# A change to a kernel

A Trainium2 kernel in Tile for eight cores. Each change is traced through the code before it is run; then its result is given, and at the end why.

## The inputs

From the reference program:

~~~python
kernel_name = 'mk_sandwich_d1_jaxref_r8_d1a82f'
~~~

The reference program's inputs, by name, type and shape, before any split over the cores:

~~~text
L0_attn_x: bfloat16 [8, 512, 128]
L0_attn_Wq: bfloat16 [128, 128]
L0_attn_Wk1: bfloat16 [128, 128]
L0_attn_Wk2: bfloat16 [128, 128]
L0_attn_Wv: bfloat16 [128, 128]
L0_attn_Wo: bfloat16 [128, 128]
L0_attn_lambda_logit: bfloat16 [16]
L0_ffn_gate_w: bfloat16 [8, 128]
L0_ffn_w1: bfloat16 [8, 128, 352]
L0_ffn_w2: bfloat16 [8, 352, 128]
L0_ffn_w3: bfloat16 [8, 128, 352]
L0_ffn_sw1: bfloat16 [128, 192]
L0_ffn_sw2: bfloat16 [192, 128]
L0_ffn_sw3: bfloat16 [128, 192]
~~~

## The kernel

This version passes the check below. Lines that stand in the diff are not repeated here, as marked.

~~~python
import ml_dtypes
import numpy as np
import concourse.bass as bass
from concourse import mybir
from concourse.libnrt import PhysicalAddress, get_dma_mask_from_physical, logical_to_physical_core_id
BF = mybir.dt.bfloat16
F32 = mybir.dt.float32
I32 = mybir.dt.int32
ACT = mybir.ActivationFunctionType
ALU = mybir.AluOpType
B, T, D, H, HD = 8, 512, 128, 16, 8
NT = T // 128
NE, EH, SH = 8, 352, 192
SCALE = HD ** -0.5
EPS = 1e-5
ZLOW, ZHIGH = 1e-13, 1e13
def input_shard_spec():
    return {"L0_attn_x": (("core_a", "core_b", "hbm"), None, None)}
def _constants():
    ident = np.eye(128, dtype=np.float32)
    sel = np.zeros((128, 4, 128), np.float32)
    for i in range(4):
        for g in range(4):
            for d in range(HD):
                sel[(4 * i + g) * HD + d, g, 32 * i + d] = 1
    bias = np.zeros((128, 2), np.float32)
    bias[np.arange(4) * 32 + 8, 0] = 1
    bias[np.arange(4) * 32 + 9, 1] = 1
    return np.concatenate([ident, sel.reshape(128, 512), bias], 1).astype(ml_dtypes.bfloat16)
def kernel(tc, ins, outs):
    nc = tc.nc
    out = outs[0]
    x = ins["L0_attn_x"]
    w = {k: ins["L0_attn_" + k] for k in ("Wq", "Wk1", "Wk2", "Wv", "Wo")}
    lamx = ins["L0_attn_lambda_logit"]
    f = {k: ins["L0_ffn_" + k] for k in ("gate_w", "w1", "w2", "w3", "sw1", "sw2", "sw3")}
    cdram = nc.inline_tensor(_constants(), name="own_consts")
    with (
        tc.sbuf_pool(name="c", bufs=1) as C,
        tc.sbuf_pool(name="s", bufs=3) as SM,
        tc.sbuf_pool(name="d", bufs=2) as W2,
        tc.sbuf_pool(name="m", bufs=4) as W3,
        tc.psum_pool(name="big", bufs=2) as PB,
        tc.psum_pool(name="misc", bufs=2) as PM,
        tc.psum_pool(name="one", bufs=2) as PO,
    ):
        xs = C.tile([128, NT, D], BF, name="xs")
        cst = C.tile([128, 642], BF, name="cst")
        wn = {k: C.tile([128, 128], BF, name="wn_" + k) for k in w}
        lam = C.tile([128, H], BF, name="lam_in")
        gwn = C.tile([NE, 128], BF, name="gwn")
        xr = x[0].rearrange("(t p) d -> p t d", p=128)
        nc.sync.dma_start(out=xs[:], in_=xr)
        nc.scalar.dma_start(out=cst[:], in_=cdram[:, :])
        nc.sync.dma_start(out=wn["Wq"][:], in_=w["Wq"][:, :])
        nc.gpsimd.dma_start(out=wn["Wk1"][:], in_=w["Wk1"][:, :])
        nc.sync.dma_start(out=wn["Wk2"][:], in_=w["Wk2"][:, :])
        nc.scalar.dma_start(out=wn["Wv"][:], in_=w["Wv"][:, :])
        nc.sync.dma_start(out=lam[:], in_=lamx[:].partition_broadcast(128))
        nc.sync.dma_start(out=wn["Wo"][:], in_=w["Wo"][:, :])
        last_small = nc.sync.dma_start(out=gwn[:], in_=f["gate_w"][:, :])
        w1 = C.tile([128, NE, EH], BF, name="w1")
        w3 = C.tile([128, NE, EH], BF, name="w3")
        w2 = C.tile([128, NE, 3, 128], BF, name="w2")
        sw1 = C.tile([128, 256], BF, name="sw1")
        sw3 = C.tile([128, 256], BF, name="sw3")
        sw2 = C.tile([128, 2, 128], BF, name="sw2")
        def load_experts():
            nc.gpsimd.memset(sw1[:, SH:], 0.0)
            nc.gpsimd.memset(sw3[:, SH:], 0.0)
            nc.gpsimd.memset(sw2[64:128, 1, :], 0.0)
            nc.sync.dma_start(out=w1[:], in_=f["w1"].rearrange("e d f -> d e f"))
            nc.sync.dma_start(out=w3[:], in_=f["w3"].rearrange("e d f -> d e f"))
            nc.sync.dma_start(out=sw1[:, :SH], in_=f["sw1"][:, :])
            nc.sync.dma_start(out=sw3[:, :SH], in_=f["sw3"][:, :])
            for c in range(2):
                nc.sync.dma_start(out=w2[:, :, c, :],
                                  in_=f["w2"][:, c * 128:(c + 1) * 128, :].rearrange("e p d -> p e d"))
            nc.sync.dma_start(out=w2[0:96, :, 2, :], in_=f["w2"][:, 256:352, :].rearrange("e p d -> p e d"))
            nc.sync.dma_start(out=sw2[:, 0, :], in_=f["sw2"][0:128, :])
            nc.sync.dma_start(out=sw2[0:64, 1, :], in_=f["sw2"][128:192, :])
            nc.sync.dma_start(out=every[:, :, :], in_=x[:, :, :].to_broadcast([B - 1, T, D]))
        ident = cst[:, 0:128]
        sel = cst[:, 128:640]
        nhalf = C.tile([128, NT], F32, name="nhalf")
        nc.gpsimd.memset(nhalf[:], -0.5)
        ones = C.tile([128, 1], BF, name="ones")
        nc.gpsimd.memset(ones[:], 1.0)
# ... lines 89 to 95 stand in the diff
        nc.scalar.activation(warm[:], warm[:], ACT.Exp)
        def rstd(var, n, tag):
            v = SM.tile([128, n], F32, name="v_" + tag)
            nc.vector.tensor_scalar(v[:], var, EPS, None, ALU.add)
            r = SM.tile([128, n], F32, name="r_" + tag)
            nc.gpsimd.tensor_tensor(r[:], v[:], nhalf[:, 0:n], ALU.pow)
            return r
        def stats(src, tag):
            st = SM.tile([128, 6], F32, name="st_" + tag)
            nc.vector.bn_stats(st[:], src)
            mv = SM.tile([128, 2], F32, name="mv_" + tag)
            nc.vector.bn_aggr(mv[:], st[:])
            return mv, rstd(mv[:, 1:2], 1, tag)
        wt = {}
        for n, k in enumerate(("Wq", "Wk1", "Wk2")):
            ps = PB.tile([128, 512], F32, name="big")
            nc.tensor.matmul(ps[:], lhsT=wn[k][:], rhs=sel, start=True, stop=True)
            wt[k] = C.tile([128, 4, 128], BF, name="wt_" + k)
            nc.scalar.copy(wt[k][:].rearrange("p g c -> p (g c)"), ps[:])
        mv1 = C.tile([128, NT, 2], F32, name="mv1")
        for t in range(NT):
            st = SM.tile([128, 6], F32, name="st1")
            nc.vector.bn_stats(st[:], xs[:, t, :])
            nc.vector.bn_aggr(mv1[:, t, :], st[:])
        r1 = rstd(mv1[:, :, 1], NT, "x")
        xn = C.tile([128, NT, D], BF, name="xn")
        xT_ps = PM.tile([128, NT, 128], BF, name="misc")
        for t in range(NT):
            nc.vector.tensor_scalar(xn[:, t, :], xs[:, t, :], mv1[:, t, 0:1], r1[:, t:t + 1], ALU.subtract, ALU.mult)
            nc.tensor.transpose(xT_ps[:, t, :], xn[:, t, :], ident)
        xT = C.tile([128, T], BF, name="xT")
        for n in range(2):
            (nc.vector.tensor_copy, nc.scalar.copy)[n](
                xT[:, n * 256:(n + 1) * 256], xT_ps[:, 2 * n:2 * n + 2].rearrange("p t q -> p (t q)"))
        kb = C.tile([128, 2], F32, name="kbias")
# ... lines 131 to 137 stand in the diff
            for _ in range(count):
                k, g = order.pop(0)
                pool = next(banks)
                ps = pool.tile([128, 512], F32, name="misc" if pool is PM else "OM")
                nc.tensor.matmul(ps[:], lhsT=wt[("Wq", "Wk1", "Wk2")[k]][:, g, :], rhs=xT[:], start=True, stop=True)
                if k == 0:
                    nc.vector.tensor_copy(QT[:, g, :], ps[:])
                elif k == 1 and g < 2:
                    nc.scalar.activation(KT[0][:, g, :], ps[:], ACT.Identity, bias=kb[:, 0:1])
                else:
                    nc.vector.tensor_scalar(KT[k - 1][:, g, :], ps[:], kb[:, k - 1:k], None, ALU.add)
# ... lines 149 to 161 stand in the diff
            nc.vector.tensor_scalar(lamb[:], lamt[:], 0.5, 0.5, ALU.mult, ALU.add)
            ps = PM.tile([128, 128], BF, name="misc")
            nc.tensor.transpose(ps[:], wn["Wo"][:], ident)
            st = SM.tile([128, 6], F32, name="st_w")
# ... lines 166 to 175 stand in the diff
        pairs = {1: (0, 3), 0: (1, 2)}
        pair_of = {j: p for p, js in pairs.items() for j in js}
        NG = {4: 1, 3: 1, 2: 2, 1: 4}
        E = {j: [C.tile([128, 4, 4, (j + 1) * 128], BF, name=f"E{j}{t}") for t in range(2)] for j in range(NT)}
        OM = {}
        rbs = {}
        xfT = {}
        combs = {}
        def scores(j, i0, g0, t):
            nk, ng = j + 1, NG[j + 1]
            S = PB.tile([128, 2, 512], F32, name="big")
            for s in range(ng):
                for k in range(nk):
                    for b in range(2):
                        i, g = i0 + b, g0 + s
                        nc.tensor.matmul(
                            S[:, b, (s * nk + k) * 128:(s * nk + k + 1) * 128],
                            lhsT=KT[t][32 * i:32 * i + 32, g, k * 128:(k + 1) * 128],
                            rhs=QT[32 * i:32 * i + 32, g, j * 128:(j + 1) * 128],
                            start=True, stop=True)
            last_exp[0] = nc.scalar.activation(
                E[j][t][:, i0:i0 + 2, g0:g0 + ng, :],
                S[:, :, 0:ng * nk * 128].rearrange("p b (s k) -> p b s k", s=ng),
                ACT.Exp, scale=SCALE)
            dg = E[j][t][:, i0:i0 + 2, g0:g0 + ng, j * 128:nk * 128]
            nc.gpsimd.affine_select(
                out=dg, in_=dg, pattern=[[0, 2], [0, ng], [1, 128]], compare_op=ALU.is_ge,
                fill=0.0, base=0, channel_multiplier=-1)
        def values_of(j, i0, g0, t):
            nk, ng = j + 1, NG[j + 1]
            if g0 == 0 and t == 0:
                OM[j, i0] = PO.tile([128, 2, 8, HD + 1], F32, name="OM")
            O = OM[j, i0]
            for b in range(2):
                for s in range(ng):
                    i, g = i0 + b, g0 + s
                    h = 4 * i + g
                    for k in range(nk):
                        nc.tensor.matmul(
                            O[:, t, h - 4 * i0, :], lhsT=E[j][t][:, i, g, k * 128:(k + 1) * 128],
                            rhs=V[:, k, h, :], start=k == 0, stop=k == j)
        Osb = C.tile([128, NT, 2, H, HD + 1], F32, name="Osb")
        MSb = C.tile([128, NT, H], F32, name="MSb")
        MS = {}
        def drain(j, i0):
            nc.scalar.copy(Osb[:, j, :, 4 * i0:4 * i0 + 8, :], OM[j, i0][:])
        def drain_sums(j, i0):
            nc.scalar.copy(MSb[:, j, 4 * i0:4 * i0 + 8], MS[j, i0][:])
        def ratio(j, i0):
            O = Osb[:, j]
            if i0 == 0:
                rbs[j] = C.tile([128, H], BF, name=f"rb{j}")
            hs = slice(4 * i0, 4 * i0 + 8)
            rz = SM.tile([128, 8], F32, name="rz")
            nc.vector.reciprocal(rz[:], O[:, 1, hs, HD])
            rl = SM.tile([128, 8], F32, name="rl")
            nc.vector.tensor_tensor(rl[:], O[:, 0, hs, HD], rz[:], ALU.mult)
            nc.vector.tensor_tensor(rbs[j][:, hs], rl[:], lamb[:, hs], ALU.mult)
        def spread(j, i0):
            rb = rbs[j]
            Rs = W2.tile([128, 8, 128], BF, name="Rs")
            out = []
            for b in range(2):
                R = PM.tile([128, 4, 128], F32, name="misc")
                for g in range(4):
# ... lines 241 to 251 stand in the diff
            nk = j + 1
            Ms[j, i] = W3.tile([128, 4, nk, 128], BF, name="M")
            e2 = E[j][1][:, i].rearrange("p g (k q) -> p g k q", k=nk)
            nc.vector.tensor_tensor(Ms[j, i][:], e2, R.unsqueeze(2).to_broadcast([128, 4, nk, 128]), ALU.mult)
        def maxima(j, i):
            M = Ms[j, i]
            nc.vector.tensor_tensor(M[:], M[:], E[j][0][:, i].rearrange("p g (k q) -> p g k q", k=j + 1), ALU.max)
        def sums(j, i):
            M = Ms[j, i]
            i0 = i & 2
            if i == i0:
                MS[j, i0] = PM.tile([128, 8], F32, name="misc")
            for g in range(4):
                h = 4 * (i - i0) + g
                for k in range(j + 1):
                    nc.tensor.matmul(MS[j, i0][:, h:h + 1], lhsT=M[:, g, k], rhs=ones[:],
                                     start=k == 0, stop=k == j)
        n2s, dds, yTs, xfTs, combs, xes, Ys = {}, {}, {}, {}, {}, {}, {}
# ... lines 270 to 277 stand in the diff
            nc.vector.tensor_tensor(n2s[p][:, pairs[p].index(j)], O[:, 0, :, 0:HD], n1[:, :, 0:HD], ALU.subtract)
            bb = SM.tile([128, H], F32, name="bb")
            nc.vector.tensor_tensor(bb[:], O[:, 0, :, HD], n1[:, :, HD], ALU.add)
            cc = SM.tile([128, H], F32, name="cc")
            nc.vector.scalar_tensor_tensor(cc[:], MSb[:, j], 2.0, bb[:], ALU.mult, ALU.subtract)
# ... lines 283 to 427 stand in the diff
                nc.vector.tensor_tensor(mine[:, j, :], yn[:], x1[:, j, :], ALU.add)
        flag = C.tile([1, 1], I32, name="flag")
        def judge():
            z = Osb[:, :, :, :, HD]
            hi = SM.tile([128, 1], F32, name="hi")
            nc.vector.tensor_reduce(hi[:], z, mybir.AxisListType.XYZ, ALU.max)
            lo = SM.tile([128, 1], F32, name="lo")
            nc.vector.tensor_reduce(lo[:], z, mybir.AxisListType.XYZ, ALU.min)
            low = SM.tile([128, 1], F32, name="low")
            nc.vector.tensor_scalar(low[:], lo[:], ZLOW, None, ALU.is_lt)
            bad = SM.tile([128, 1], BF, name="bad")
            nc.vector.scalar_tensor_tensor(bad[:], hi[:], ZHIGH, low[:], ALU.is_gt, ALU.add)
            ps = PM.tile([128, 1], F32, name="misc")
            nc.tensor.matmul(ps[0:1, :], lhsT=bad[:], rhs=ones[:], start=True, stop=True)
            nc.vector.tensor_copy(flag[:], ps[0:1, :])
        def row_maxima(j):
            nk = j + 1
            stage = C.tile([128, 4, 128], BF, name="stage")
            nc.vector.memset(stage[:], 0.0)
            for i in range(4):
                for g in range(4):
                    for t in range(2):
                        ps = PM.tile([128, 512], F32, name="misc")
                        nc.tensor.matmul(ps[:, 0:nk * 128], lhsT=QT[32 * i:32 * i + 32, g, j * 128:(j + 1) * 128],
                                         rhs=KT[t][32 * i:32 * i + 32, g, 0:nk * 128], start=True, stop=True)
                        sr = SM.tile([128, 512], F32, name="sr")
                        nc.vector.tensor_copy(sr[:, 0:nk * 128], ps[:, 0:nk * 128])
                        dg = sr[:, j * 128:nk * 128]
                        nc.gpsimd.affine_select(out=dg, in_=dg, pattern=[[-1, 128]], compare_op=ALU.is_ge,
                                                fill=-3e38, base=0, channel_multiplier=1)
                        m = SM.tile([128, 1], F32, name="rowmax")
                        nc.vector.tensor_reduce(m[:], sr[:, 0:nk * 128], mybir.AxisListType.X, ALU.max)
                        r = 32 * i + 8 + t
                        nc.vector.tensor_scalar(stage[:, g, r:r + 1], m[:], -1.0, None, ALU.mult)
            ps = PM.tile([128, 4, 128], F32, name="misc")
            for g in range(4):
# ... lines 464 to 469 stand in the diff
            OM.clear()
            for j in reversed(range(NT)):
                row_maxima(j)
                for i0 in (0, 2):
                    for g0 in range(0, 4, NG[j + 1]):
                        for t in range(2):
                            scores(j, i0, g0, t)
                            values_of(j, i0, g0, t)
                    drain(j, i0)
                    ratio(j, i0)
                    for b, r in enumerate(spread(j, i0)):
                        scale(j, i0 + b, r)
                        maxima(j, i0 + b)
                        sums(j, i0 + b)
                    drain_sums(j, i0)
# ... lines 485 to 496 stand in the diff
                finish(p)
        units = [(j, i0, g0, t) for j, i0 in ((3, 0), (3, 2), (0, 0), (0, 2), (2, 0), (2, 2), (1, 0), (1, 2))
                 for g0 in range(0, 4, NG[j + 1]) for t in range(2)]
        NU = len(units)
        LAG = 3
        due = {}
        def at(n, fn, *args):
            due.setdefault(n, []).append((fn, args))
        Rs = {}
        def spread_to(j, i0):
            for b, r in enumerate(spread(j, i0)):
                Rs[j, i0 + b] = r
        def scale_by(j, i):
            scale(j, i, Rs[j, i])
# ... lines 511 to 518 stand in the diff
            (1, 2): (44, 45, 45, (46, 46), (46, 46), (47, 47), 48),
        }
        for (j, i0), v in halves.items():
            at(v[0], drain, j, i0)
            at(v[1], ratio, j, i0)
        for (j, i0), (_, _, b_, c, d, e, s) in halves.items():
            at(b_, spread_to, j, i0)
            for b in range(2):
                at(c[b], scale_by, j, i0 + b)
                at(d[b], maxima, j, i0 + b)
                at(e[b], sums, j, i0 + b)
            at(s, drain_sums, j, i0)
        av = {}
        for u in range(NU):
            s = u + LAG if u < 40 else (43, 43, 44, 44)[u - 40]
            av.setdefault(s, []).append(u)
# ... lines 535 to 558 stand in the diff
            project(4)
            n = 0
            while n < NU or due:
                if n < NU:
                    scores(*units[n])
                if n == 1:
                    values()
                if n == 0:
                    load_experts()
                project(start.get(n, 0))
                if n == 5:
                    small_weights()
                for u in av.get(n, ()):
                    values_of(*units[u])
                for fn, args in due.pop(n, []):
                    fn(*args)
                n += 1
        unsafe = nc.values_load(flag[0:1, 0:1], engines=[mybir.EngineType.PE, mybir.EngineType.DVE,
                                                         mybir.EngineType.Activation, mybir.EngineType.Pool],
                                min_val=0, max_val=256,
                                skip_runtime_bounds_check_because="a count of at most 2 for each of 128 partitions")
        with tc.If(unsafe > 0, preferred_fallthrough_block=False):
            redo()
        with tc.collective(replica_groups=[list(range(8))], shared_outs=[every[:]], sems=1) as cc:
            (recv,) = cc.sems
            for arm in tc.SwitchCoreId([mybir.EngineType.Pool], n=128):
                rank = arm.logical % 8
                phys = [logical_to_physical_core_id(arm.logical - rank + r, arm.node_id_4) for r in range(8)]
                masks = [get_dma_mask_from_physical(p, phys[0]) for p in phys]
                if rank == 0:
                    cc.wait_entry_barrier(synchronizes=[every[:]])
                    cc.wait_inc(recv, sum(bin(m).count("1") for m in masks[1:]), acquire=[every[:]])
                else:
                    pa = PhysicalAddress.from_phys(phys[0], node_id=arm.node_id_4)
                    cc.remote_dma(
                        every[rank - 1].rearrange("(t p) d -> p t d", p=128), mine[:],
                        remote_sem=recv, pid=pa.pnc, routing_id=pa.rid, dma_engine_mask=masks[rank])
        nc.sync.dma_start(out=out[0].rearrange("(t p) d -> p t d", p=128), in_=mine[:])
        nc.sync.dma_start(out=out[1:8], in_=every[:, :, :])
~~~

## The check

Each version is built for the chip and then run in the instruction-level simulator with its race detector on. The run must end, and the outputs must be finite and agree with the reference within bounds. A version can fail by a data race, a semaphore race, a deadlock, NaN or inf, wrong values, a read of memory that it has not written, or a refusal by the build. The simulator fills memory that was never written with NaN and refuses most reads of bytes that still belong to an earlier tile. Tile gives a tile its slot at its first write; tiles of one tag take their slots in the order in which the code first writes them, while other ready work may be reordered; a deadlock over slots is found when the kernel is built.

## Change 1, to the kernel above

~~~diff
--- before.py
+++ after.py
@@ -89,7 +89,7 @@
         V = C.tile([128, NT, H, HD + 1], BF, name="V")
         nc.gpsimd.memset(V[:, :, :, HD:HD + 1], 1.0)
         every = nc.dram_tensor("every_rows", [B - 1, T, D], BF)
-        zrow = C.tile([1, 256], BF, name="zrow")
+        zrow = C.tile([1, 384], BF, name="zrow")
         nc.gpsimd.memset(zrow[:], 0.0)
         warm = C.tile([128, 1], F32, name="warm")
         nc.gpsimd.memset(warm[:], 0.0)
@@ -131,7 +131,7 @@
         nc.vector.tensor_copy(kb[:], cst[:, 640:642])
         QT = C.tile([128, 4, T], BF, name="QT")
         KT = [C.tile([128, 4, T], BF, name=f"KT{t}") for t in range(2)]
-        wvo = C.tile([128, 2, 128], BF, name="wvo")
+        wv = C.tile([128, 128], BF, name="wv")
         order = [(k, g) for g in range(4) for k in range(3)]
         banks = iter([PM, PM, PO, PO, PM, PM, PO, PM, PM, PO, PM, PM])
         def project(count):
@@ -149,13 +149,15 @@
         def values():
             ps = PM.tile([128, 128], BF, name="misc")
             nc.tensor.transpose(ps[:], wn["Wv"][:], ident)
-            nc.vector.tensor_copy(wvo[:, 0, :], ps[:])
+            nc.vector.tensor_copy(wv[:], ps[:])
             ps = PM.tile([128, NT, 128], F32, name="misc")
             for t in range(NT):
-                nc.tensor.matmul(ps[:, t], lhsT=xT[:, t * 128:(t + 1) * 128], rhs=wvo[:, 0, :], start=True, stop=True)
+                nc.tensor.matmul(ps[:, t], lhsT=xT[:, t * 128:(t + 1) * 128], rhs=wv[:], start=True, stop=True)
             nc.vector.tensor_copy(V[:, :, :, 0:HD], ps[:].rearrange("p t (h d) -> p t h d", d=HD))
         lamb = C.tile([128, H], F32, name="lamb")
         gwT = C.tile([128, NE], BF, name="gwT")
+        wo = C.tile([128, 128 + NE], BF, name="wo")
+        xg = C.tile([128, NT, NE], F32, name="xg")
         def small_weights():
             lamt = C.tile([128, H], F32, name="lamt")
             nc.scalar.activation(lamt[:], lam[:], ACT.Tanh, scale=0.5)
@@ -166,10 +168,24 @@
             nc.vector.bn_stats(st[:], ps[:])
             mv = SM.tile([128, 2], F32, name="mv_w")
             nc.vector.bn_aggr(mv[:], st[:])
-            nc.vector.tensor_scalar(wvo[:, 1, :], ps[:], mv[:, 0:1], None, ALU.subtract)
+            nc.vector.tensor_scalar(wo[:, 0:128], ps[:], mv[:, 0:1], None, ALU.subtract)
+            st = SM.tile([NE, 6], F32, name="st_g")
+            nc.vector.bn_stats(st[:], gwn[:])
+            mv = SM.tile([NE, 2], F32, name="mv_g")
+            nc.vector.bn_aggr(mv[:], st[:])
+            gwc = C.tile([NE, 128], BF, name="gwc")
+            nc.vector.tensor_scalar(gwc[:], gwn[:], mv[:, 0:1], None, ALU.subtract)
             ps = PM.tile([128, NE], BF, name="misc")
-            nc.tensor.transpose(ps[:], gwn[:], cst[0:NE, 0:NE])
+            nc.tensor.transpose(ps[:], gwc[:], cst[0:NE, 0:NE])
             nc.vector.tensor_copy(gwT[:], ps[:])
+            ps = PM.tile([128, NT + 1, NE], F32, name="misc")
+            nc.tensor.matmul(ps[:, NT], lhsT=wn["Wo"][:], rhs=gwT[:], start=True, stop=True)
+            for t in range(NT):
+                nc.tensor.matmul(ps[:, t], lhsT=xT[:, t * 128:(t + 1) * 128], rhs=gwT[:], start=True, stop=True)
+            nc.vector.tensor_copy(wo[:, 128:128 + NE], ps[:, NT])
+            sd = SM.tile([128, NT], F32, name="sd")
+            nc.vector.scalar_tensor_tensor(sd[:], mv1[:, :, 1], EPS, r1[:], ALU.add, ALU.mult)
+            nc.vector.tensor_tensor(xg[:], ps[:, 0:NT], sd[:].unsqueeze(2).to_broadcast([128, NT, NE]), ALU.mult)
         x1 = C.tile([128, NT, D], F32, name="x1")
         mine = C.tile([128, NT, D], BF, name="mine")
         last_exp = [None]
@@ -241,11 +257,11 @@
                     h = 4 * (i0 + b) + g
                     nc.tensor.matmul(R[:, g, :], lhsT=rb[:, h:h + 1].to_broadcast([128, 128]), rhs=ident,
                                      start=True, stop=True)
-                if True:
-                    nc.scalar.copy(Rs[:, 4 * b:4 * b + 4], R[:])
-                    out.append(Rs[:, 4 * b:4 * b + 4])
-                else:
+                if j == 0:
                     out.append(R[:])
+                    continue
+                (nc.vector.tensor_copy if j == 3 else nc.scalar.copy)(Rs[:, 4 * b:4 * b + 4], R[:])
+                out.append(Rs[:, 4 * b:4 * b + 4])
             return out
         Ms = {}
         def scale(j, i, R):
@@ -270,8 +286,8 @@
         def difference(j):
             p = pair_of[j]
             if p not in n2s:
-                n2s[p] = C.tile([128, 2, H, HD], F32, name=f"n2{p}")
-                dds[p] = C.tile([128, 2, H], F32, name=f"dd{p}")
+                n2s[p] = C.tile([128, len(pairs[p]), H, HD], F32, name=f"n2{p}")
+                dds[p] = C.tile([128, len(pairs[p]), H], F32, name=f"dd{p}")
             O = Osb[:, j]
             n1 = SM.tile([128, H, HD + 1], F32, name="n1")
             nc.vector.tensor_tensor(n1[:], O[:, 1], rbs[j][:].unsqueeze(2).to_broadcast([128, H, HD + 1]), ALU.mult)
@@ -283,145 +299,174 @@
             nc.vector.scalar_tensor_tensor(dds[p][:, pairs[p].index(j)], O[:, 0, :, HD], 1e-6, cc[:], ALU.mult, ALU.max)
         aos = {}
         def normalize(p):
-            wd = SM.tile([128, 2, H], F32, name="wd")
+            nb = len(pairs[p])
+            wd = SM.tile([128, nb, H], F32, name="wd")
             nc.vector.reciprocal(wd[:], dds[p][:])
-            aos[p] = C.tile([128, 2, H, HD], BF, name=f"ao{p}")
-            nc.vector.tensor_tensor(aos[p][:], n2s[p][:], wd[:].unsqueeze(3).to_broadcast([128, 2, H, HD]), ALU.mult)
+            aos[p] = C.tile([128, nb, H, HD], BF, name=f"ao{p}")
+            nc.vector.tensor_tensor(aos[p][:], n2s[p][:], wd[:].unsqueeze(3).to_broadcast([128, nb, H, HD]), ALU.mult)
         aTs = {}
+        def bank(p, shape, dt):
+            return (PM, PO)[p == 0].tile(shape, dt, name=("misc", "OM")[p == 0])
         def flip_out(p):
-            ps = (PM, PO)[p == 0].tile([128, 2, 128], BF, name=("misc", "OM")[p == 0])
-            for b in range(2):
+            nb = len(pairs[p])
+            ps = bank(p, [128, nb, 128], BF)
+            for b in range(nb):
                 nc.tensor.transpose(ps[:, b], aos[p][:, b].rearrange("p h d -> p (h d)"), ident)
-            aTs[p] = C.tile([128, 2, 128], BF, name=f"aT{p}")
+            aTs[p] = C.tile([128, nb, 128], BF, name=f"aT{p}")
             nc.scalar.copy(aTs[p][:], ps[:])
-        def stats2(get, tag):
-            mv = SM.tile([128, 2, 2], F32, name="mv_" + tag)
-            sts = [SM.tile([128, 6], F32, name="st_" + tag) for b in range(2)]
-            for b in range(2):
+        def stats_of(nb, get, tag):
+            mv = SM.tile([128, nb, 2], F32, name="mv_" + tag)
+            sts = [SM.tile([128, 6], F32, name=f"st_{tag}{b}") for b in range(nb)]
+            for b in range(nb):
                 nc.vector.bn_stats(sts[b][:], get(b))
-            for b in range(2):
+            for b in range(nb):
                 nc.vector.bn_aggr(mv[:, b], sts[b][:])
-            return mv, rstd(mv[:, :, 1], 2, tag)
-        xfs, ys = {}, {}
+            return mv, rstd(mv[:, :, 1], nb, tag)
+        xfs, ys, ths = {}, {}, {}
         def project_out(p):
-            y = (PM, PO)[p == 0].tile([128, 2, 128], F32, name=("misc", "OM")[p == 0])
-            for b in range(2):
-                nc.tensor.matmul(y[:, b], lhsT=aTs[p][:, b], rhs=wvo[:, 1, :], start=True, stop=True)
-            ys[p] = y, *stats2(lambda b: y[:, b], "a")
+            nb = len(pairs[p])
+            y = bank(p, [128, nb, 128 + NE], F32)
+            for b in range(nb):
+                nc.tensor.matmul(y[:, b], lhsT=aTs[p][:, b], rhs=wo[:], start=True, stop=True)
+            ys[p] = y, *stats_of(nb, lambda b: y[:, b, 0:128], "a")
         def residual(p):
             y, mv, rs = ys[p]
-            for b in range(2):
-                j = pairs[p][b]
-                nc.vector.scalar_tensor_tensor(x1[:, j, :], y[:, b], rs[:, b:b + 1], xs[:, j, :], ALU.mult, ALU.add)
-            ys[p] = stats2(lambda b: x1[:, pairs[p][b], :], "b")
+            for b, j in enumerate(pairs[p]):
+                nc.vector.scalar_tensor_tensor(x1[:, j, :], y[:, b, 0:128], rs[:, b:b + 1], xs[:, j, :],
+                                               ALU.mult, ALU.add)
+            ys[p] = y, rs, *stats_of(len(pairs[p]), lambda b: x1[:, pairs[p][b], :], "b")
+        def route(p):
+            nb = len(pairs[p])
+            y, rs, _, _ = ys[p]
+            lg = SM.tile([128, nb, NE], F32, name=f"lg{p}")
+            for b, j in enumerate(pairs[p]):
+                nc.vector.scalar_tensor_tensor(lg[:, b], y[:, b, 128:128 + NE], rs[:, b:b + 1], xg[:, j, :],
+                                               ALU.mult, ALU.add)
+            mx = SM.tile([128, nb, 8], F32, name=f"mx{p}")
+            for b in range(nb):
+                nc.vector.max(mx[:, b], lg[:, b])
+            ls = SM.tile([128, nb, NE], F32, name=f"ls{p}")
+            nc.vector.tensor_tensor(ls[:], lg[:], mx[:, :, 0:1].to_broadcast([128, nb, NE]), ALU.subtract)
+            mk = SM.tile([128, nb, NE], F32, name=f"mk{p}")
+            nc.vector.tensor_tensor(mk[:], lg[:], mx[:, :, 1:2].to_broadcast([128, nb, NE]), ALU.is_ge)
+            ths[p] = ls, mk
         def norm_in(p):
-            mv, rs = ys[p]
-            xfs[p] = C.tile([128, 2, D], BF, name=f"xf{p}")
-            for b in range(2):
-                nc.vector.tensor_scalar(xfs[p][:, b], x1[:, pairs[p][b], :], mv[:, b, 0:1], rs[:, b:b + 1],
+            nb = len(pairs[p])
+            _, _, mv, rs = ys[p]
+            xfs[p] = C.tile([128, nb, D], BF, name=f"xf{p}")
+            for b, j in enumerate(pairs[p]):
+                nc.vector.tensor_scalar(xfs[p][:, b], x1[:, j, :], mv[:, b, 0:1], rs[:, b:b + 1],
                                         ALU.subtract, ALU.mult)
         def flip_in(p):
-            ps = (PM, PO)[p == 0].tile([128, 2, 128], BF, name=("misc", "OM")[p == 0])
-            for b in range(2):
+            nb = len(pairs[p])
+            ps = bank(p, [128, nb, 128], BF)
+            for b in range(nb):
                 nc.tensor.transpose(ps[:, b], xfs[p][:, b], ident)
-            xfTs[p] = C.tile([128, 2, 128], BF, name=f"xfT{p}")
+            xfTs[p] = C.tile([128, nb, 128], BF, name=f"xfT{p}")
             nc.vector.tensor_copy(xfTs[p][:], ps[:])
-        ths = {}
-        def route(p):
-            lg = (PM, PO)[p == 0].tile([128, 2, NE], F32, name=("misc", "OM")[p == 0])
-            for b in range(2):
-                nc.tensor.matmul(lg[:, b], lhsT=xfTs[p][:, b], rhs=gwT[:], start=True, stop=True)
-            mx = SM.tile([128, 2, 8], F32, name="mx")
-            for b in range(2):
-                nc.vector.max(mx[:, b], lg[:, b])
-            ls = SM.tile([128, 2, NE], F32, name="ls")
-            nc.vector.tensor_tensor(ls[:], lg[:], mx[:, :, 0:1].to_broadcast([128, 2, NE]), ALU.subtract)
-            mk = SM.tile([128, 2, NE], F32, name="mk")
-            nc.vector.tensor_tensor(mk[:], lg[:], mx[:, :, 1:2].to_broadcast([128, 2, NE]), ALU.is_ge)
-            ths[p] = ls, mk
         def squash(p):
+            nb = len(pairs[p])
             ls, mk = ths[p]
-            th = SM.tile([128, 2, NE], F32, name="th")
-            nc.scalar.activation(th[:], ls[:], ACT.Tanh, scale=0.5)
+            rs = ys[p][3]
+            lz = SM.tile([128, nb, NE], F32, name=f"lz{p}")
+            nc.vector.tensor_tensor(lz[:], ls[:], rs[:].unsqueeze(2).to_broadcast([128, nb, NE]), ALU.mult)
+            th = SM.tile([128, nb, NE], F32, name=f"th{p}")
+            nc.scalar.activation(th[:], lz[:], ACT.Tanh, scale=0.5)
             ths[p] = th, mk
         def combine(p):
+            nb = len(pairs[p])
             th, mk = ths[p]
-            dn = SM.tile([128, 2, NE], F32, name="dn")
+            dn = SM.tile([128, nb, NE], F32, name=f"dn{p}")
             nc.vector.tensor_scalar(dn[:], th[:], -1.0, 1.0, ALU.mult, ALU.add)
-            rd = SM.tile([128, 2, NE], F32, name="rd")
+            rd = SM.tile([128, nb, NE], F32, name=f"rd{p}")
             nc.vector.reciprocal(rd[:], dn[:])
-            ex = SM.tile([128, 2, NE], F32, name="ex")
+            ex = SM.tile([128, nb, NE], F32, name=f"ex{p}")
             nc.vector.scalar_tensor_tensor(ex[:], th[:], 1.0, rd[:], ALU.add, ALU.mult)
-            zs = SM.tile([128, 2], F32, name="zs")
+            zs = SM.tile([128, nb], F32, name=f"zs{p}")
             nc.vector.tensor_reduce(zs[:], ex[:], mybir.AxisListType.X, ALU.add)
-            zr = SM.tile([128, 2], F32, name="zr")
+            zr = SM.tile([128, nb], F32, name=f"zr{p}")
             nc.vector.reciprocal(zr[:], zs[:])
-            em = SM.tile([128, 2, NE], F32, name="em")
+            em = SM.tile([128, nb, NE], F32, name=f"em{p}")
             nc.vector.tensor_tensor(em[:], ex[:], mk[:], ALU.mult)
-            combs[p] = C.tile([128, 2, NE], BF, name=f"comb{p}")
-            nc.vector.tensor_tensor(combs[p][:], em[:], zr[:].unsqueeze(2).to_broadcast([128, 2, NE]), ALU.mult)
+            combs[p] = C.tile([128, nb, NE], BF, name=f"comb{p}")
+            nc.vector.tensor_tensor(combs[p][:], em[:], zr[:].unsqueeze(2).to_broadcast([128, nb, NE]), ALU.mult)
+        CAP = {p: (8, 4, 2)[len(js) - 1] for p, js in pairs.items()}
+        def split(ps, p, m):
+            q = len(pairs[p]) * 128
+            if q == 384:
+                return ps[:, 0:m, 0:q]
+            return ps[:].rearrange("p a b -> p (a b)").rearrange("p (s q) -> p s q", q=q)[:, 0:m]
         def weigh(p, e0):
+            nb, m = len(pairs[p]), CAP[p]
             if e0 == 0:
-                xes[p] = C.tile([128, NE, 2, 128], BF, name=f"xe{p}")
-            CB = PB.tile([128, 4, 2, 128], F32, name="big")
-            for e in range(4):
-                for b in range(2):
-                    nc.tensor.matmul(CB[:, e, b], lhsT=combs[p][:, b, e0 + e:e0 + e + 1].to_broadcast([128, 128]),
+                xes[p] = C.tile([128, NE, nb * 128], BF, name=f"xe{p}")
+            CB = split(PB.tile([128, 2, 512], F32, name="big"), p, m)
+            for e in range(m):
+                for b in range(nb):
+                    nc.tensor.matmul(CB[:, e, b * 128:(b + 1) * 128],
+                                     lhsT=combs[p][:, b, e0 + e:e0 + e + 1].to_broadcast([128, 128]),
                                      rhs=ident, start=True, stop=True)
-            nc.scalar.copy(xes[p][:, e0:e0 + 4], CB[:])
+            nc.scalar.copy(xes[p][:, e0:e0 + m], CB)
         def weigh_by(p, e0):
-            nc.vector.tensor_tensor(xes[p][:, e0:e0 + 4], xes[p][:, e0:e0 + 4],
-                                    xfTs[p][:].unsqueeze(1).to_broadcast([128, 4, 2, 128]), ALU.mult)
+            nb, m = len(pairs[p]), CAP[p]
+            xt = xfTs[p][:].rearrange("p b q -> p (b q)")
+            nc.vector.tensor_tensor(xes[p][:, e0:e0 + m], xes[p][:, e0:e0 + m],
+                                    xt.unsqueeze(1).to_broadcast([128, m, nb * 128]), ALU.mult)
         nosync = mybir.DependencyInfo(mybir.DependencyClass.NoSync, mybir.DependencyReason.DATA)
         full = [(e, c, 128) for e in range(NE) for c in range(2)]
         part = [(e, 2, 96) for e in range(NE)]
-        groups = [[(NE, 0, 128), (NE, 1, 128)]] + [full[n:n + 4] for n in range(0, 16, 4)] + [part[0:4], part[4:8]]
-        NG2 = len(groups)
+        groups = {p: [[(NE, 0, 128), (NE, 1, 128)]] + [full[n:n + m] for n in range(0, 16, m)]
+                  + [part[n:n + m] for n in range(0, 8, m)] for p, m in CAP.items()}
         def upw(ws, shared, e, c, n):
             return shared[:, c * 128:c * 128 + n] if e == NE else ws[:, e, c * 128:c * 128 + n]
         sgs, hhs = {}, {}
+        def blocks(p, name):
+            q = len(pairs[p]) * 128
+            t = W3.tile([128, 1024], BF, name=name)
+            return t[:, 0:CAP[p] * q].rearrange("p (s q) -> p s q", q=q)
         def gate(p, gi):
-            grp = groups[gi]
-            n, m = grp[0][2], len(grp)
+            grp = groups[p][gi]
+            n, m, w = grp[0][2], len(grp), CAP[p] // 2
             xt = xfTs[p][:].rearrange("p b q -> p (b q)")
-            sg = W3.tile([128, 4, 256], BF, name="sg")
-            for h in range(0, m, 2):
-                G = PM.tile([128, 2, 256], F32, name="misc")
-                for s, (e, c, _) in enumerate(grp[h:h + 2]):
+            sg = blocks(p, "sg")
+            for h in range(0, m, w):
+                G = split(PM.tile([128, 1, 512], F32, name="misc"), p, min(w, m - h))
+                for s, (e, c, _) in enumerate(grp[h:h + w]):
                     nc.tensor.matmul(G[0:n, s, :], lhsT=upw(w1, sw1, e, c, n), rhs=xt, start=True, stop=True)
-                si = nc.scalar.activation(sg[0:n, h:h + 2], G[0:n], ACT.Silu)
+                si = nc.scalar.activation(sg[0:n, h:min(h + w, m)], G[0:n], ACT.Silu)
                 if last_exp[0] is not None:
                     tc.add_manual_dep(si.ins, last_exp[0].ins.name, nosync, reason="one table switch")
             sgs[p, gi] = sg
         def up(p, gi):
-            grp = groups[gi]
+            grp = groups[p][gi]
             n, m = grp[0][2], len(grp)
-            hh = W3.tile([128, 4, 256], BF, name="hh")
-            U = PB.tile([128, 4, 256], F32, name="big")
+            xt = xfTs[p][:].rearrange("p b q -> p (b q)")
+            hh = blocks(p, "hh")
+            U = split(PB.tile([128, 2, 512], F32, name="big"), p, m)
             for s, (e, c, _) in enumerate(grp):
-                rhs = xfTs[p][:] if e == NE else xes[p][:, e]
                 nc.tensor.matmul(U[0:n, s, :], lhsT=upw(w3, sw3, e, c, n),
-                                 rhs=rhs.rearrange("p b q -> p (b q)"), start=True, stop=True)
-            nc.vector.tensor_tensor(hh[0:n, 0:m], U[0:n, 0:m], sgs[p, gi][0:n, 0:m], ALU.mult)
+                                 rhs=xt if e == NE else xes[p][:, e], start=True, stop=True)
+            nc.vector.tensor_tensor(hh[0:n, 0:m], U[0:n], sgs[p, gi][0:n, 0:m], ALU.mult)
             hhs[p, gi] = hh
         def down(p, gi):
-            grp = groups[gi]
+            nb = len(pairs[p])
+            grp = groups[p][gi]
             n = grp[0][2]
+            last = gi == len(groups[p]) - 1
             if gi == 0:
-                Ys[p] = PO.tile([128, 2, 128], F32, name="OM")
-                nc.tensor.matmul(Ys[p][:], lhsT=zrow[:, 0:128], rhs=zrow[:], start=True, stop=False)
+                Ys[p] = PO.tile([128, nb, 128], F32, name="OM")
+                nc.tensor.matmul(Ys[p][:], lhsT=zrow[:, 0:128], rhs=zrow[:, 0:nb * 128], start=True, stop=False)
             for s, (e, c, _) in enumerate(grp):
-                for b in range(2):
+                for b in range(nb):
                     nc.tensor.matmul(Ys[p][:, b], lhsT=hhs[p, gi][0:n, s, b * 128:(b + 1) * 128],
                                      rhs=sw2[0:n, c, :] if e == NE else w2[0:n, e, c, :],
-                                     start=False, stop=gi == NG2 - 1 and s == len(grp) - 1 and b == 1)
-            if gi == NG2 - 1:
-                fin[p] = stats2(lambda b: Ys[p][:, b], "c")
+                                     start=False, stop=last and s == len(grp) - 1 and b == nb - 1)
+            if last:
+                fin[p] = stats_of(nb, lambda b: Ys[p][:, b], "c")
         fin = {}
         def finish(p):
             mv, rs = fin[p]
-            for b in range(2):
-                j = pairs[p][b]
+            for b, j in enumerate(pairs[p]):
                 yn = SM.tile([128, D], F32, name="yn")
                 nc.vector.tensor_scalar(yn[:], Ys[p][:, b], mv[:, b, 0:1], rs[:, b:b + 1],
                                         ALU.subtract, ALU.mult)
@@ -464,6 +509,7 @@
                 nc.tensor.matmul(ps[:, g], lhsT=stage[:, g, :], rhs=ident, start=True, stop=True)
             q = QT[:, :, j * 128:(j + 1) * 128]
             nc.vector.tensor_tensor(q, q, ps[:], ALU.add)
+        CHAIN = (normalize, flip_out, project_out, residual, route, norm_in, flip_in, squash, combine)
         def redo():
             last_exp[0] = None
             n2s.clear()
@@ -485,12 +531,12 @@
                 difference(j)
             last_exp[0] = None
             for p in (1, 0):
-                for fn in (normalize, flip_out, project_out, residual, norm_in, flip_in, route, squash, combine):
+                for fn in CHAIN:
                     fn(p)
-                for e in range(0, NE, 4):
+                for e in range(0, NE, CAP[p]):
                     weigh(p, e)
                     weigh_by(p, e)
-                for gi in range(NG2):
+                for gi in range(len(groups[p])):
                     gate(p, gi)
                     up(p, gi)
                     down(p, gi)
@@ -511,8 +557,8 @@
         halves = {
             (3, 0): (10, 11, 12, (14, 16), (15, 17), (18, 19), 20),
             (3, 2): (18, 19, 20, (22, 24), (23, 25), (26, 27), 28),
-            (0, 0): (20, 21, 22, (26, 26), (26, 26), (28, 28), 29),
-            (0, 2): (22, 23, 24, (27, 28), (27, 28), (30, 30), 31),
+            (0, 0): (20, 21, 25, (25, 25), (25, 25), (28, 28), 29),
+            (0, 2): (22, 23, 27, (27, 27), (27, 27), (30, 30), 31),
             (2, 0): (30, 31, 32, (33, 35), (34, 36), (38, 39), 40),
             (2, 2): (38, 39, 40, (41, 42), (41, 43), (44, 45), 46),
             (1, 0): (42, 43, 43, (44, 44), (44, 45), (46, 46), 47),
@@ -535,24 +581,24 @@
         for j, n in ((3, 29), (0, 32), (2, 46), (1, 48)):
             at(n, difference, j)
         def chain(p, *slots):
-            for fn, n in zip((normalize, flip_out, project_out, residual, norm_in, flip_in, route, squash, combine), slots):
+            for fn, n in zip(CHAIN, slots):
                 at(n, fn, p)
-        def experts(p, gates, ups, downs):
-            for gi in range(NG2):
-                at(gates[gi], gate, p, gi)
-                at(ups[gi], up, p, gi)
-                at(downs[gi], down, p, gi)
-            at(downs[-1] + 1, finish, p)
+        def experts(p, g, u, d):
+            for gi in range(len(groups[p])):
+                at(g + gi, gate, p, gi)
+                at(u + gi, up, p, gi)
+                at(d + gi, down, p, gi)
+            at(d + len(groups[p]), finish, p)
         def weighs(p, *slots):
-            for e, n in zip(range(0, NE, 4), slots):
+            for e, n in zip(range(0, NE, CAP[p]), slots):
                 at(n, weigh, p, e)
                 at(n + 1, weigh_by, p, e)
-        chain(1, 32, 33, 34, 36, 37, 38, 39, 40, 41)
-        chain(0, 48, 49, 50, 51, 52, 52, 53, 54, 54)
-        weighs(1, 43, 44)
-        weighs(0, 55, 55)
-        experts(1, range(44, 51), range(46, 53), range(48, 55))
-        experts(0, range(53, 60), (55, 57, 58, 59, 60, 61, 62), (57, 59, 60, 61, 62, 63, 64))
+        chain(1, 32, 33, 34, 36, 36, 37, 38, 39, 40)
+        chain(0, 48, 49, 50, 51, 51, 52, 52, 53, 53)
+        weighs(1, 42, 43)
+        weighs(0, 54, 54)
+        experts(1, 44, 46, 48)
+        experts(0, 53, 56, 58)
         at(58, judge)
         start = {0: 2, 1: 2, 2: 2, 3: 1, 4: 1}
         with tc.manual_schedule(engines={mybir.EngineType.Pool}):
~~~

### Trace

1. The hunks in order.
 - zrow grows to [1, 384].
 - wvo is split into wv [128,128] and wo [128,136]; xg [128,4,8] is new.
 - small_weights centres the gate weights and adds one "misc" PSUM tile.
 - spread returns PSUM for j == 0 and uses a vector copy for j == 3.
 - n2s, dds and the chain take nb = len(pairs[p]).
 - project_out yields 136 columns; route reads that tile, before norm_in.
 - squash multiplies by the second rstd.
 - weigh, gate, up and down go through `split`, `blocks` and CAP.
 - redo loops over CHAIN.
 - The schedule moves j = 0 halves, chains, weighs and experts.

2. Sizes. pairs is {1: (0, 3), 0: (1, 2)}, so nb = 2 and CAP = (8, 4, 2)[1] = 4 for both p. q = 256, so the 384 branch of `split` never runs. For "big" [128,2,512] the flattening gives 4 blocks of 256, all kept where m = 4. For G [128,1,512] it gives 2, with w = 2. Groups per p: one of 2 entries, four of 4, two of 4, seven in all as before. Group 0 has m = 2: h = 0 only, min(2, 2) = 2. Each 256-column fp32 output is 1 KiB inside one 2 KiB bank. The block `t[:, 0:1024]` is again [128,4,256]. The shapes agree.

3. zrow: `rhs=zrow[:, 0:nb * 128]` is 256 columns and the memset covers all 384. Ys still opens with one start=True over both halves and every later matmul has start=False, so no later first_mm clears the bits.

4. Is the folded routing the same mathematics? wo[:, 0:128] holds the transpose of Wo, centred, so y[q,m] is the sum over k of ao[q,k]·Wo[m,k]. The new matmul `lhsT=wn["Wo"][:], rhs=gwT[:]` contracts partition m and gives [k, e], the sum over m of Wo[m,k]·gwc[e,m]. That is the right column block for rhs wo. Using uncentred Wo is harmless since gwc rows sum to about zero.
 For x: xT holds (x − mean)·r1, and `sd` = (var + EPS)·r1 = 1/r1, so xg = x·gwc. Then lg = y_g·rs + xg is x1·gwc, and the true logit is lg times the second rstd. That factor is positive, so `is_ge` on unscaled lg picks the same top two, and squash scales ls before the Tanh. A remaining question is bf16 rounding near ties: the old route rounded xf to bf16, the new one xn, gwc and Wo·gwc. Errors are of similar size; the bound is not printed, so a small residue stays.

5. Tuple contents. residual sets `ys[p] = y, rs, *stats_of(...)`, that is (y, rs, mv2, rs2). route takes the first two, norm_in the last two, squash index 3. Correct names each time.

6. New reads against first writes. wv is written in values() before its matmuls. wo[:, 0:128], wo[:, 128:136] and xg are all written in small_weights at n = 5, and first read at 34 and 36. r1 is tag r_x, allocated once, so it is intact at n = 5; mv1 is in the one-slot pool C. gwn has arrived by DMA through a tracked write. gwc is [8,128], transposed against an 8×8 identity. redo re-reads wo and xg, which nothing printed overwrites.

7. Operand rules. `xg` has one PSUM input and one SBUF broadcast; lg has in0 in PSUM and in1 in SBUF. For j == 0, scale has R in PSUM and e2 in SBUF. The Trainium skill's PSUM page allows VectorE one PSUM tensor input, so all three are legal. The new outputs from PSUM go to SBUF, and no gpsimd op gains a PSUM operand. project_out's tile is 2·136·4 = 1088 bytes, one bank. The second start=True in it clears bits but nothing accumulates there afterwards.

8. Can R held in PSUM for j == 0 deadlock "misc", which has two slots? At n = 25: spread(0,0) writes R0 and R1; earlier R tiles were copied and MS[3,0] drained at 20. Both scales follow at 25. At n = 26 sums(3,2) takes MS[3,2], live until 28. At n = 27 the list runs sums(3,3), then spread(0,2), since (3,2) is registered earlier. R0 takes the free slot and R1 must wait for MS[3,2] or R0. scale(0,2) needs only R0, E[0][1] and an "M" slot, and drain_sums(3,2) needs only PE work issued already. Neither needs R1.

9. Does that scale get its "M" slot? W3 has four. The order is (3,2), (3,3), (0,0), (0,1), then (0,2) and (0,3). (0,2) reuses the slot freed by sums(3,2) at 26, and (0,3) the one freed by sums(3,3) at 27, both issued before R1's matmuls. Thus no cycle arises. (0,0) and (0,1) are freed at 28, after drain_sums(3,2) releases MS[3,2] for MS[0,0].

10. redo with j = 0: R0 and R1 fill "misc"; scale of b = 0 frees R0; sums takes MS there; scale of b = 1 reads R1. It goes on. The `Rs` tile from W2 is then never written, and a slot comes only at first write, so none is held.

11. Does y held until route starve a bank? For p = 1 it holds one "misc" slot from 34 to 36, and the next "misc" tile is at 38 (flip_in or MS). For p = 0 it is in "OM": OM[1,2] is drained at 44, Ys[1] holds one slot from 48 to finish at 55, and flip_out, y, flip_in rotate through the other at 49, 50, 52. y is freed by route at 51, before flip_in. Ys[0] comes at 58. Held.

12. Order inside slots. chain(0): residual and route at 51, norm_in and flip_in at 52, squash and combine at 53, each in CHAIN order. weigh at 54, weigh_by at 55, gate from 53 after flip_in, up(0,0) at 56 on the shared weights, up(0,1) at 57 on xes, down from 58. For p = 1: combine 40, weigh 42 and 43, weigh_by 43 and 44, ups from 46. sg for p = 0 leads its up by three groups, within four buffers. Reads come after their producers throughout.

13. SBUF growth: xg 128, gwc 256, zrow 256 and small SM tiles, a few KiB at most. The large tiles do not grow.

14. Weighing. No step leaves a failure. The riskiest access is the PSUM R of j = 0 at n = 27 beside MS[3,2]; it is closed by `scale_by` at 27 with its M slot freed by sums issued earlier. The remaining doubt is numeric, routing near ties. The forecast is a pass.

Verdict before the run: it passes the check (chance of passing: 82 in 100).

### Result

The version passed the check.

## Why change 1 passed

A near version deadlocked:

~~~text
concourse.bass_interp.DeadlockException: Deadlock detected!
Tile M_950 (needed by I-951, InstTensorTensor from kernel.py::271) is waiting for a slot of tag 'M' (without tag= or offset=, a tile's tag is its name) of pool 'm' (bufs=4); all of that tag's slots are held by M_802, M_852, M_913, M_916.
Tile misc_896 (needed by I-897, InstMatmult from kernel.py::283) is waiting for a slot of tag 'misc' (without tag= or offset=, a tile's tag is its name) of pool 'misc' (bufs=2); all of that tag's slots are held by misc_855, misc_860.
[cut]
~~~

From that version to this one:

~~~diff
--- before.py
+++ after.py
@@ -558,6 +558,6 @@
             (3, 0): (10, 11, 12, (14, 16), (15, 17), (18, 19), 20),
             (3, 2): (18, 19, 20, (22, 24), (23, 25), (26, 27), 28),
-            (0, 0): (20, 21, 22, (26, 26), (26, 26), (28, 28), 29),
-            (0, 2): (22, 23, 24, (27, 28), (27, 28), (30, 30), 31),
+            (0, 0): (20, 21, 25, (25, 25), (25, 25), (28, 28), 29),
+            (0, 2): (22, 23, 27, (27, 27), (27, 27), (30, 30), 31),
             (2, 0): (30, 31, 32, (33, 35), (34, 36), (38, 39), 40),
             (2, 2): (38, 39, 40, (41, 42), (41, 43), (44, 45), 46),
@@ -594,10 +594,10 @@
                 at(n, weigh, p, e)
                 at(n + 1, weigh_by, p, e)
-        chain(1, 33, 33, 34, 35, 35, 36, 36, 37, 37)
-        chain(0, 49, 50, 51, 52, 53, 53, 54, 55, 55)
-        weighs(1, 43, 44)
-        weighs(0, 57, 58)
+        chain(1, 32, 33, 34, 36, 36, 37, 38, 39, 40)
+        chain(0, 48, 49, 50, 51, 51, 52, 52, 53, 53)
+        weighs(1, 42, 43)
+        weighs(0, 54, 54)
         experts(1, 44, 46, 48)
-        experts(0, 54, 56, 58)
+        experts(0, 53, 56, 58)
         at(58, judge)
         start = {0: 2, 1: 2, 2: 2, 3: 1, 4: 1}
~~~

The place that could break is `if j == 0: out.append(R[:])`: for j = 0 both R tiles stay in the two-slot "misc" tag until `scale` has read them.

The near version ran `spread_to(0, 2)` at 24 but its scales at 27 and 28. By the hunk headers, line 271 is the multiply of `scale` and line 283 the matmul of `sums`. Counted in code order, misc_855 and misc_860, which follow M_852 and stand one tile and four matmuls apart, are those two R tiles, misc_896 is MS[3,2] (sums at 26), and M_950 is the "M" tile of `scale(0, 2)`. M_802 and M_852 are then those of (3,2) and (3,3), M_913 and M_916 those of (0,0) and (0,1). The cycle: R needs `scale(0, 2)`, which needs an "M" slot; M_802 is freed by `sums(3, 2)`, which needs a "misc" slot held by R.

Here `(0, 2): (22, 23, 27, (27, 27), ...)` puts that spread after `sums(3, 2)` at 26 and `sums(3, 3)` at 27. MS[3,2] is thus written before R of (0,2), and two "M" slots are freed without R. `(0, 0)` likewise spreads and scales at 25, before MS[3,2].

The rule, first writes of one tag in code order with a bounded slot count, comes from the stated behaviour of Tile; the message shows both waits.

On a chip. No chip run of this version is shown, and a pass in the simulator leaves that open.

The trace in hindsight. The forecast was right. Steps 8 and 9 decided it: they followed R of j = 0 beside MS[3,2], found that `drain_sums(3,2)` does not need R1, and gave `scale(0,2)` its "M" slot from `sums(3,2)` at 26. The near version's deadlock runs through exactly those two tags. Step 4 left open bf16 rounding of the routing near ties, since the check's bound is not printed; the pass settles that for the test's inputs only. The trace named no second fault.

To carry over. When a change leaves a PSUM tile held until a later consumer, list the first writes of its tag in code order and check that the consumer's own output slot is not freed only by work queued behind that tile.
